# Rescheduling the start-up weight splits of the shared experts onto ScalarE/VectorE, and splitting the first unit's sample loads between the SP and ACT queues

A Trainium2 kernel in raw Bass, reviewed for correctness before it was run.

## The reference

~~~python
import numpy as np
import jax
import jax.numpy as jnp
def _softmax(x, axis=-1):
    return jax.nn.softmax(x, axis=axis)
def _gelu(x):
    return jax.nn.gelu(x, approximate=True)
def _silu(x):
    return jax.nn.silu(x)
def _sigmoid(x):
    return jax.nn.sigmoid(x)
def _layernorm(x, axis=-1, eps=1e-05):
    m = jnp.mean(x, axis=axis, keepdims=True)
    v = jnp.var(x, axis=axis, keepdims=True)
    return (x - m) / jnp.sqrt(v + eps)
def _scatter_add(tgt, idx, src, axis=0):
    return tgt.at[idx].add(src)
def _segment_sum(src, seg, n):
    return jax.ops.segment_sum(src, seg, n)
kernel_name = 'mk_cond_resid_d2_seqx_r4_6b2098'
def setup_inputs(seed: int=0):
    np.random.seed(seed)
    _w = jnp.asarray
    def _rec_inputs():
        import jax
        import jax.numpy as jnp
        _rk = jax.random.key(seed)
        x = -0.0003929 + 0.9999 * jax.random.normal(jax.random.fold_in(_rk, 1), (128, 64, 256), jnp.float32)
        _lenS = 64 - jax.random.randint(jax.random.fold_in(_rk, 7), (128,), 0, max(1, 64 // 4) + 1, jnp.int32)
        _lenS2 = 64 - jax.random.randint(jax.random.fold_in(_rk, 8), (128,), 0, max(1, 64 // 4) + 1, jnp.int32)
        itok_B_0_2 = jax.random.randint(jax.random.fold_in(_rk, 11), (128,), 0, 3, jnp.int32)
        condB_zX = jax.random.uniform(jax.random.fold_in(_rk, 12), (128,), jnp.float32, 0.0, 0.983423)
        condB_zY = jax.random.uniform(jax.random.fold_in(_rk, 13), (128,), jnp.float32, 0.0, 0.979075)
        condB_zR = jax.random.uniform(jax.random.fold_in(_rk, 14), (128,), jnp.float32, 0.0, 0.9968)
        return (x, itok_B_0_2, condB_zX, condB_zY, condB_zR)
    x, itok_B_0_2, condB_zX, condB_zY, condB_zR = _rec_inputs()
    def _L0_cond_setup():
        import jax, jax.numpy as jnp
        import numpy as np
        B, S, D, F, E = (8, 512, 256, 1024, 5)
        def _dense(x, wi_, wo_):
            return jax.nn.relu(x @ wi_) @ wo_
        key = jax.random.key(seed)
        ks = jax.random.split(key, 9)
        sc = 0.02
        return {'hidden_states': jax.random.normal(ks[0], (B, S, D), jnp.float32), 'type_label': jax.random.randint(ks[1], (B,), 0, E, jnp.int32), 'wi': jax.random.normal(ks[2], (E, D, F), jnp.float32) * sc, 'wo': jax.random.normal(ks[3], (E, F, D), jnp.float32) * sc, 'swi': jax.random.normal(ks[4], (2, D, F), jnp.float32) * sc, 'swo': jax.random.normal(ks[5], (2, F, D), jnp.float32) * sc, 'g1': jax.random.normal(ks[6], (3 * D, D), jnp.float32) * sc, 'g2': jax.random.normal(ks[7], (D, 3), jnp.float32) * sc}
    _L0_cond_all = _L0_cond_setup()
    _L0_cond_in = {k: v for k, v in _L0_cond_all.items() if k in ('wi', 'wo', 'swi', 'swo', 'g1', 'g2')}
    del _L0_cond_all
    def _L1_cond_setup():
        import jax, jax.numpy as jnp
        import numpy as np
        key = jax.random.key(seed)
        k1, k2, k3, k4 = jax.random.split(key, 4)
        B, H, W = (64, 256, 256)
        return {'y': jax.random.uniform(k1, (B, H, W), dtype=jnp.float32), 'zX': jax.random.uniform(k2, (B, 1), dtype=jnp.float32), 'zY': jax.random.uniform(k3, (B, 1), dtype=jnp.float32), 'zR': jax.random.uniform(k4, (B, 1), dtype=jnp.float32), 'dx': 1, 'dy': 1}
    _L1_cond_all = _L1_cond_setup()
    _L1_cond_in = {k: v for k, v in _L1_cond_all.items() if k in ()}
    del _L1_cond_all
    return {'x': x, 'itok_B_0_2': itok_B_0_2, 'condB_zX': condB_zX, 'condB_zY': condB_zY, 'condB_zR': condB_zR, 'L0_cond_wi': _L0_cond_in['wi'], 'L0_cond_wo': _L0_cond_in['wo'], 'L0_cond_swi': _L0_cond_in['swi'], 'L0_cond_swo': _L0_cond_in['swo'], 'L0_cond_g1': _L0_cond_in['g1'], 'L0_cond_g2': _L0_cond_in['g2']}
def reference(x, itok_B_0_2, condB_zX, condB_zY, condB_zR, L0_cond_wi, L0_cond_wo, L0_cond_swi, L0_cond_swo, L0_cond_g1, L0_cond_g2):
    import jax
    import jax.numpy as jnp
    def _L0_cond_ref(hidden_states, type_label, wi, wo, swi, swo, g1, g2):
        import jax, jax.numpy as jnp
        import numpy as np
        B, S, D, F, E = (8, 512, 256, 1024, 5)
        def _dense(x, wi_, wo_):
            return jax.nn.relu(x @ wi_) @ wo_
        x = hidden_states
        s0 = _dense(x, swi[0], swo[0])
        s1 = _dense(x, swi[1], swo[1])
        wi_sel = wi[type_label]
        wo_sel = wo[type_label]
        h = jax.nn.relu(jnp.einsum('bsd,bdf->bsf', x, wi_sel))
        eo = jnp.einsum('bsf,bfd->bsd', h, wo_sel)
        gate_in = jnp.concatenate([eo[:, 0], s0[:, 0], s1[:, 0]], axis=-1)
        w = jax.nn.softmax(jax.nn.relu(gate_in @ g1) @ g2, axis=-1)
        w = w[:, :, None, None]
        return eo * w[:, 0] + s0 * w[:, 1] + s1 * w[:, 2]
    def _L1_cond_ref(y, zX, zY, zR, dx, dy):
        import jax, jax.numpy as jnp
        import numpy as np
        yp_x = jnp.pad(y, ((0, 0), (0, 0), (1, 1)), mode='reflect')
        lap_x = (yp_x[:, :, :-2] - 2.0 * y + yp_x[:, :, 2:]) / (dx * dx)
        yp_y = jnp.pad(y, ((0, 0), (1, 1), (0, 0)), mode='reflect')
        lap_y = (yp_y[:, :-2, :] - 2.0 * y + yp_y[:, 2:, :]) / (dy * dy)
        du_dt = zX[:, :, None] * lap_x + zY[:, :, None] * lap_y + zR[:, :, None] * y * (1.0 - y)
        return du_dt
    x = x + _L0_cond_ref(x, itok_B_0_2, L0_cond_wi, L0_cond_wo, L0_cond_swi, L0_cond_swo, L0_cond_g1, L0_cond_g2)
    x = x + _L1_cond_ref(x, condB_zX[:, None], condB_zY[:, None], condB_zR[:, None], 1, 1)
    return x
_drawn_inputs = setup_inputs
def setup_inputs(seed=0):
    import zlib
    import numpy as np
    out = dict(_drawn_inputs(seed))
    spreads = {}
    factors = {'L0_cond_g1': 8.0, 'L0_cond_g2': 8.0}
    for name, (base, spread) in spreads.items():
        noise = np.random.default_rng([zlib.crc32(name.encode()), seed]).standard_normal(out[name].shape)
        drawn = base * np.exp(spread * noise) if base else spread * noise
        out[name] = jnp.asarray(drawn.astype(out[name].dtype))
    for name, factor in factors.items():
        out[name] = (out[name] * factor).astype(out[name].dtype)
    return out
~~~

## The kernel before

This version passed the check below.

Parts that the change does not touch are left out, as marked.

~~~python
from contextlib import ExitStack
import concourse.bass as bass
from concourse import mybir
F32 = mybir.dt.float32
F32R = mybir.dt.float32r
I32 = mybir.dt.int32
ALU = mybir.AluOpType
ACT = mybir.ActivationFunctionType
AX_X = mybir.AxisListType.X
NS, S, D, F, E = 128, 64, 256, 1024, 5
NC = F // 128
NBIG, NSMALL = 14, 7
NU = NBIG + NSMALL
NSLOT = 8 * NBIG + 4 * NSMALL
NT = NS // 8
HRING = 3
NH = 4
LAG = 2
ROWS_AT = 3
LAST_ORDER = (0, 3, 1, 2)
PRE, EXP, SH = "pre", "exp", "sh"
PASSES = ([(PRE, i) for i in range(2)] + [(EXP, u) for u in range(NU)] +
          [(SH, 2 * t + b) for t in range(NT) for b in range(2)])
FIRST = 2 + NU
NP = len(PASSES)
CHUNKS = [(n, c) for n in range(NP) for c in range(NC)]
G = len(CHUNKS)
def width(n):
    kind, i = PASSES[n]
    return 128 if kind == PRE else 512 if kind == SH or i < NBIG else 256
def blocks(n):
    return width(n) // 128
# ... lines 33 to 37 left out
ACC = {}
# ... lines 39 to 43 left out
def tile_parts(n, c):
    if n == 0 or n >= FIRST - 1:
        return []
    tile = tile_of(n) + 1
    big = tile <= NBIG
    if c == 4:
        return [(tile, 0 if big else None)]
    return [(tile, 1)] if c == 5 and big else []
T_ORDER = ["counts"]
for _n, _c in CHUNKS:
    if (_n, _c) == (0, ROWS_AT):
        T_ORDER.append("rows")
    T_ORDER += tile_parts(_n, _c)
    if (_n, _c) == (2, 6):
        T_ORDER.append("gate s")
    if (_n, _c) == (FIRST, 6):
        T_ORDER.append("gate e")
    if (_n, _c) == (FIRST, 7):
        T_ORDER.append("hidden")
    if (_n, _c) == (FIRST + 1, 0):
        T_ORDER.append("logits")
    if (_n, _c) == (FIRST + 1, 1):
        T_ORDER.append("spread")
T_AT = {key: i + 1 for i, key in enumerate(T_ORDER)}
XT_ORDER = [key for key in T_ORDER if isinstance(key, tuple)]
XT_AT = {key: i + 1 for i, key in enumerate(XT_ORDER)}
def next_tile(n, c):
    if c != 4 or n < FIRST - 1 or n >= NP - 2:
        return None
    if n == FIRST - 1:
        return 0
    t, b = PASSES[n][1] // 2, PASSES[n][1] % 2
    return t + 1 if b == 1 else None
LAST_PASS = {tile_of(n): n for n in range(NP)}
def tile_last(tile):
    return (tile, 1) if (tile, 1) in T_AT else (tile, None)
SHARED_CUTS = {(0, 0): (0, 0), (0, 2): (0, 2), (0, 4): (0, 1), (0, 6): (0, 3), (0, 7): (1, 0), (1, 1): (1, 1),
               (1, 2): (1, 2), (1, 3): (1, 3)}
UNIT_CUTS = {(1, 5): [(2, 0)], (1, 6): [(2, 2)], (2, 1): [(2, 1)]}
POOL_CUTS = ((0, 0), (0, 2))
def cuts_at(n, c):
    if (n, c) in SHARED_CUTS:
        return [SHARED_CUTS[n, c]]
    if (n, c) in UNIT_CUTS:
        return UNIT_CUTS[n, c]
    out = []
    if 2 <= n < 1 + NU and c in (2, 3, 5, 6):
        out.append((n + 1, {2: 0, 3: 2, 5: 1, 6: 3}[c]))
    if (n, c) == (2, 2):
        out.append((2, 3))
    return out
CUT_ORDER = [k for n, c in CHUNKS for k in cuts_at(n, c)]
CUT_HI = {k: i + 1 for i, k in enumerate(CUT_ORDER)}
CUT_LO = {k: i + 1 for i, k in enumerate([k for k in CUT_ORDER if k not in POOL_CUTS])}
CUT_LO_POOL = {k: i + 1 for i, k in enumerate(POOL_CUTS)}
def slots_of(u):
    return (8 * u, 8) if u < NBIG else (8 * NBIG + 4 * (u - NBIG), 4)
class Tally:
    def __init__(self, sem):
        self.sem = sem
        self.n = 0
    def up(self, k=1):
        self.n += k
        return self.sem, k
def cond_resid_program(nc, x, itok, zx, zy, zr, wi, wo, swi, swo, g1, g2, out):
    eo_d = nc.dram_tensor("eo_scratch", (NS + NSLOT, S, D), F32, kind="Internal").ap()
    ctx = ExitStack()
    with ctx:
        def sb(name, shape, dt=F32, c=ctx):
            return c.enter_context(nc.sbuf_tensor(name, shape, dt))
        def sem(name):
            return ctx.enter_context(nc.semaphore(name))
        SWH = [sb(f"swh{i}", [128, 2, F], F32R) for i in range(2)]
        SWL = [sb(f"swl{i}", [128, 2, F], F32R) for i in range(2)]
        SWO = [sb(f"swo{i}", [128, NC, 2 * D], F32R) for i in range(2)]
        HH = sb("hh", [128, NH, 512], F32R)
        HL = sb("hl", [128, NH, 512], F32R)
        XH = [sb(f"xh{i}", [128, 1024], F32R) for i in range(2)]
        XL = [sb(f"xl{i}", [128, 1024], F32R) for i in range(2)]
        XF = sb("xf", [128, 2, 128])
        HF = sb("hf", [128, NH, 128])
        XS = [sb(f"xs{i}", [128, 4, D]) for i in range(2)]
        EO = [sb(f"eo{i}", [128, 4, D]) for i in range(2)]
# ... lines 127 to 144 left out
        rowf = sb("rowf", [1, 2, NSLOT])
        tab = sb("tab", [1, 3, NSLOT], I32)
        S01 = sb("s01", [128, 2, D])
        gT = sb("gT", [128, 6, 128])
# ... lines 149 to 151 left out
        WB = sb("wb", [128, 6, NT])
        NZ = sb("nz", [128, NT])
        C2 = sb("c2", [128, NT])
        with ExitStack() as early:
            EWH = [sb(f"ewh{i}", [128, 2, F], F32R, early) for i in range(2)]
            EWL = [sb(f"ewl{i}", [128, 2, F], F32R, early) for i in range(2)]
            EWO = [sb(f"ewo{i}", [128, NC, 2 * D], F32R, early) for i in range(2)]
            RW = [sb(f"rw{i}", [128, 1024], F32, early) for i in range(4)]
        EI = [sb(f"ei{i}", [128, 4, D]) for i in range(2)]
        Y = [sb(f"y{i}", [128, 6, D]) for i in range(2)]
        SS = sb("ss", [128, 4, D])
        QQ = sb("qq", [128, 4, D])
        OT = [sb(f"ot{i}", [128, 4, D]) for i in range(2)]
# ... lines 165 to 170 left out
        hbank = [ctx.enter_context(nc.psum_tensor(f"hbank{i}", [128, 512], F32)) for i in range(HRING)]
        tbank = ctx.enter_context(nc.psum_tensor("tbank", [128, 512], F32))
        acc = [ctx.enter_context(nc.psum_tensor(f"acc{i}", [128, 512], F32)) for i in range(4)]
# ... lines 174 to 177 left out
        acc_done = sem("acc_done")
        acc_hi = sem("acc_hi")
        acc_free = sem("acc_free")
        t_prod = sem("t_prod")
        t_hi = sem("t_hi")
        t_free = sem("t_free")
        x0_prod = sem("x0_prod")
        x0_done = sem("x0_done")
        w_in = [[sem(f"w_in{i}{p}") for p in range(4)] for i in range(2)]
        u_in = [sem(f"u_in{p}") for p in range(4)]
        w_hi = sem("w_hi")
        w_lo = sem("w_lo")
        w_lo_pool = sem("w_lo_pool")
        xb_in = [sem(f"xb_in{i}") for i in range(2)]
        xz_done = sem("xz_done")
        xt_hi = sem("xt_hi")
        xt_lo = sem("xt_lo")
        x_in = [sem(f"x_in{i}") for i in range(2)]
        eo_out = [sem(f"eo_out{i}") for i in range(2)]
        dve_seq = sem("dve_seq")
        quad = sem("quad")
        gate_exp = sem("gate_exp")
        consts = sem("consts")
        lapx = sem("lapx")
        itok_in = sem("itok_in")
# ... lines 203 to 208 left out
        XB, XZ = RW[0:2], RW[2]
# ... lines 210 to 220 left out
        def weight_set(n):
            kind, i = PASSES[n]
            return 2 + i if kind == EXP else i % 2
        def raw(ws, p):
            flat = (QQ, OT[0], EO[1], EO[0])[p][:].rearrange("q j d -> q (j d)") if ws == 1 else RW[p][:]
            return flat.rearrange("q (k f) -> q k f", k=2) if p < 2 else flat.rearrange("q (c d) -> q c d", c=4)
        def cut_parts(ws, p):
            wh, wl, woc = weights(ws)
            if p < 2:
                return wh[:, :, p * 512:(p + 1) * 512], wl[:, :, p * 512:(p + 1) * 512]
            cs = slice((p - 2) * 4, (p - 1) * 4)
            return woc[:, cs, 0:D], woc[:, cs, D:2 * D]
        def cut_done(ws, p):
            return (w_lo_pool, CUT_LO_POOL[ws, p]) if (ws, p) in POOL_CUTS else (w_lo, CUT_LO[ws, p])
        def piece_src(a, b, p):
            return a[:, :, p * 512:(p + 1) * 512] if p < 2 else b[:, (p - 2) * 4:(p - 1) * 4, :]
        def h_free(g):
            n, c = CHUNKS[g]
            if c == NC - 1:
                return acc_done, ACC[n, list(block_order(n))[-1]]
            return h_used, g + 1 - n
        def inner(t):
            return Y[t % 2][:, 1:5, :]
        def out_rows(a, t):
            return a[8 * t:8 * t + 8, :, :].rearrange("b (p j) d -> (b p) (j d)", j=4)
        x_slot = [0, 0]
        X_VAL = {}
# ... lines 248 to 251 left out
        ST_VAL = {}
# ... lines 253 to 255 left out
        AT = {}
        block = ctx.enter_context(nc.Block())
        @block.vector
        def _(e):
            V = Tally(dve_seq)
# ... lines 261 to 264 left out
            e.wait_ge(consts, 1)
            e.tensor_scalar(pid[:, 1:2], pid[:, 0:1], 7, None, ALU.bitwise_and).then_inc(*V.up())
            e.tensor_scalar(pid[:, 2:3], pid[:, 0:1], 3, None, ALU.logical_shift_right).then_inc(*V.up())
            e.wait_ge(dve_seq, V.n)
            e.tensor_copy(pidf[:], pid[:]).then_inc(*V.up())
# ... lines 270 to 280 left out
            e.wait_ge(consts, 3)
            e.tensor_scalar(oneh[:], rowi[:, 0:E], cols[:, 2:3], None, ALU.is_equal).then_inc(*V.up())
            AT["oneh"] = V.n
            e.wait_ge(t_prod, T_AT["counts"])
            e.tensor_copy(rows6[:, 5, :], tbank[:, 0:E]).then_inc(*V.up())
            e.wait_ge(dve_seq, V.n)
            e.tensor_scalar(ci[:, 0, :], tbank[:, E:2 * E], 3.0, None, ALU.add).then_inc(t_free, 1)
            e.wait_ge(x0_prod, 1)
            e.tensor_copy(XF[:].rearrange("p k n -> p (k n)"), acc[1][:, 0:256]).then_inc(x0_done, 1)
            e.wait_ge(t_free, T_AT["counts"])
            e.tensor_scalar(ci[:, 1, :], ci[:, 0, :], 2, None, ALU.logical_shift_right).then_inc(*V.up())
            e.tensor_scalar(ci[:, 2, :], ci[:, 0, :], 3, None, ALU.logical_shift_right).then_inc(*V.up())
            e.wait_ge(dve_seq, V.n)
            e.tensor_copy(rows6[:, 0:2, :], ci[:, 1:3, :]).then_inc(*V.up())
# ... lines 295 to 309 left out
            def own_rank():
                e.wait_ge(dve_seq, V.n)
                e.tensor_copy(ranki[:, 0:1], rank).then_inc(*V.up())
                e.wait_ge(dve_seq, V.n)
                e.tensor_scalar(ranki[:, 1:2], ranki[:, 0:1], 2, None, ALU.logical_shift_right).then_inc(*V.up())
                e.wait_ge(dve_seq, V.n)
                e.tensor_copy(T(4), ranki[:, 1:2]).then_inc(*V.up())
# ... lines 317 to 320 left out
                e.wait_ge(dve_seq, V.n)
                e.tensor_tensor(T(8), T(6), T(7), ALU.subtract).then_inc(*V.up())
            def own_slot():
                e.scalar_tensor_tensor(T(9), pairs, 2.0, T(4), ALU.mult, ALU.is_gt).then_inc(*V.up())
# ... lines 325 to 330 left out
                e.wait_ge(dve_seq, V.n)
                e.tensor_scalar(msel[:], rowi[:], T(12), None, ALU.is_equal).then_inc(*V.up())
                AT["msel"] = V.n
            def slot_table():
                e.wait_ge(t_prod, T_AT["rows"])
                e.tensor_copy(rowf[:].rearrange("p a n -> p (a n)"), tbank[0:1, 0:2 * NSLOT]).then_inc(*V.up())
                e.tensor_copy(tab[:, 2, :], tbank[0:1, 2 * NSLOT:3 * NSLOT]).then_inc(t_free, 1)
                e.wait_ge(dve_seq, V.n)
                e.tensor_copy(tab[:, 0, :], rowf[:, 0, :]).then_inc(*V.up())
                AT["samples"] = V.n
                e.wait_ge(consts, 7)
                e.scalar_tensor_tensor(rowf[:, 1, :], rowf[:, 1, :], 0.5, outdef[:],
                                       ALU.is_lt, ALU.mult).then_inc(*V.up())
                e.wait_ge(dve_seq, V.n)
                e.tensor_tensor(tab[:, 1, :], rowf[:, 0, :], rowf[:, 1, :], ALU.add).then_inc(*V.up())
                AT["targets"] = V.n
            def tile_low(tile, k):
                hi, lo = unit_cols(XH[tile % 2]), unit_cols(XL[tile % 2])
                e.wait_ge(t_hi, XT_AT[tile, k])
                if k is None:
                    e.tensor_tensor(lo[:, :, 0:256], tbank[:].rearrange("p (k n) -> p k n", k=2),
                                    hi[:, :, 0:256].bitcast(F32), ALU.subtract).then_inc(t_free, 1)
                else:
                    e.tensor_tensor(lo[:, k, :], tbank[:], hi[:, k, :].bitcast(F32),
                                    ALU.subtract).then_inc(t_free, 1)
            def turn_tile(t):
                if t == 0:
# ... lines 358 to 362 left out
            def tile_low_whole(t):
                tile = 1 + NU + t
                e.wait_ge(xt_hi, t + 1)
                e.tensor_tensor(XL[tile % 2][:], XZ[:], XH[tile % 2][:].bitcast(F32), ALU.subtract).then_inc(xt_lo, 1)
            def gate_masks():
                e.tensor_scalar(mask16[:], rowi[:, 0:NT], pidf[:, 2:3], None, ALU.is_equal).then_inc(*V.up())
                e.tensor_scalar(selb[:], b8[:], pidf[:, 1:2], None, ALU.is_equal).then_inc(*V.up())
                e.wait_ge(z_in, 48)
                e.wait_ge(dve_seq, V.n)
                for a in range(3, 6):
                    e.tensor_scalar(wx[:, a, :], mask16[:], vals[:, a:a + 1], None, ALU.mult).then_inc(*V.up())
            def gate_softmax():
                e.wait_ge(t_prod, T_AT["logits"])
                e.tensor_copy(sm[:, 0:3], tbank[:, 0:3]).then_inc(t_free, 1)
                e.wait_ge(t_free, T_AT["logits"])
                e.tensor_reduce(sm[:, 3:4], sm[:, 0:3], AX_X, ALU.max).then_inc(*V.up())
                e.wait_ge(dve_seq, V.n)
                e.tensor_scalar(sm[:, 4:5], sm[:, 3:4], -1.0, None, ALU.mult).then_inc(*V.up())
                AT["minus max"] = V.n
                e.wait_ge(gate_exp, 1)
# ... lines 383 to 385 left out
                e.wait_ge(dve_seq, V.n)
                e.tensor_scalar(vals[:, 0:3], sm[:, 5:8], sm[:, 9:10], None, ALU.mult).then_inc(*V.up())
                e.wait_ge(dve_seq, V.n)
                for a in range(3):
                    e.tensor_scalar(wx[:, a, :], mask16[:], vals[:, a:a + 1], None, ALU.mult).then_inc(*V.up())
                AT["gates"] = V.n
            def gate_spread():
                e.wait_ge(t_prod, T_AT["spread"])
                e.tensor_copy(WB[:].rearrange("p a t -> p (a t)"), tbank[:, 0:6 * NT]).then_inc(t_free, 1)
                e.wait_ge(t_free, T_AT["spread"])
                e.tensor_scalar(NZ[:], WB[:, 5, :], -1.0, None, ALU.mult).then_inc(*V.up())
                e.tensor_tensor(C2[:], WB[:, 3, :], WB[:, 4, :], ALU.add).then_inc(*V.up())
                e.wait_ge(dve_seq, V.n)
# ... lines 399 to 402 left out
            def hidden_low(g):
# ... lines 404 to 406 left out
                if PASSES[n][0] == PRE:
                    e.wait_ge(h_prod, g + 1)
                    if g >= NH:
                        e.wait_ge(*h_free(g - NH))
                    e.tensor_scalar(HF[:, g % NH, :], bank[:, 0:128], 0.0, None, ALU.max).then_inc(h_lo, 1)
                    return
                e.wait_ge(h_hi, g + 1 - 2 * NC)
                e.scalar_tensor_tensor(HL[:, g % NH, 0:w], bank[:, 0:w], 0.0, HH[:, g % NH, 0:w].bitcast(F32),
                                       ALU.max, ALU.subtract).then_inc(h_lo, 1)
            def evacuate(n):
                kind, i = PASSES[n]
# ... lines 418 to 421 left out
                for j in block_order(n):
# ... lines 423 to 431 left out
                    if n == NP - 1:
# ... lines 433 to 436 left out
                        AT["last", j] = V.n
            def cut_low(ws, p):
                hi, lo = cut_parts(ws, p)
                e.wait_ge(w_hi, CUT_HI[ws, p])
                e.tensor_tensor(lo, raw(ws, p), hi.bitcast(F32), ALU.subtract).then_inc(w_lo, 1)
            def residual(t):
                tile = 1 + NU + t
                e.wait_ge(ei_in[t % 2], 16 * (t // 2 + 1))
                e.wait_ge(x_in[tile % 2], X_VAL[tile])
                e.wait_ge(dve_seq, V.n)
                e.scalar_tensor_tensor(inner(t), EI[t % 2][:], WB[:, 0, t:t + 1], XS[tile % 2][:],
# ... lines 448 to 455 left out
            def lap_x(t):
                y = inner(t)
                e.wait_ge(dve_seq, V.n)
                e.tensor_tensor(SS[:, :, 1:D - 1], y[:, :, 0:D - 2], y[:, :, 2:D], ALU.add).then_inc(*V.up())
                e.tensor_scalar(SS[:, :, 0:D:D - 1], y[:, :, 1:D:D - 3], 2.0, None, ALU.mult).then_inc(*V.up())
            def react(t):
                e.wait_ge(quad, t + 1)
# ... lines 463 to 497 left out
            for g in range(G + LAG):
# ... lines 499 to 501 left out
                if g < G:
                    for tile, k in tile_parts(n, c):
                        tile_low(tile, k)
                    if next_tile(n, c) is not None:
                        turn_tile(next_tile(n, c))
                    if next_tile(n, c - 1) is not None:
                        tile_low_whole(next_tile(n, c - 1))
                if (n, c) == (2, 6):
                    e.wait_ge(t_prod, T_AT["gate s"])
                    e.tensor_copy(gT[:, 2:6, :].rearrange("p a n -> p (a n)"), tbank[:]).then_inc(t_free, 1)
                if (n, c) == (FIRST, 3):
                    gate_masks()
                if (n, c) == (FIRST, 6):
                    e.wait_ge(t_prod, T_AT["gate e"])
                    e.tensor_copy(gT[:, 0:2, :].rearrange("p a n -> p (a n)"), tbank[:, 0:256]).then_inc(t_free, 1)
                if (n, c) == (FIRST, 7):
                    e.wait_ge(t_prod, T_AT["hidden"])
                    e.tensor_scalar(z1[:].rearrange("p a n -> p (a n)"), tbank[:, 0:256], 0.0, None,
                                    ALU.max).then_inc(t_free, 1)
                if (n, c) == (FIRST + 1, 0):
                    gate_softmax()
                if (n, c) == (FIRST + 1, 1):
                    gate_spread()
                if g < G:
                    hidden_low(g)
                if (n, c) == (0, 0):
                    first_units()
                if (n, c) == (0, 1):
                    own_rank()
                if (n, c) == (0, 2):
                    own_slot()
                if g >= LAG and CHUNKS[g - LAG][1] == NC - 1:
                    evacuate(CHUNKS[g - LAG][0])
                if g < G:
                    for ws, p in cuts_at(n, c):
                        if (ws, p) not in POOL_CUTS:
                            cut_low(ws, p)
                if FIRST <= n < NP:
                    t, b = PASSES[n][1] // 2, PASSES[n][1] % 2
                    if b == 1 and c == 2:
                        residual(t)
                    if b == 1 and c == 3:
                        add_shared(t, 0)
                    if b == 0 and t >= 1:
                        if c == 1:
                            add_shared(t - 1, 1)
                        if c == 2:
                            lap_x(t - 1)
                        if c == 3:
# ... lines 551 to 559 left out
        def _(e):
# ... lines 561 to 564 left out
            e.wait_ge(consts, 5)
            e.wait_ge(x_in[0], X_VAL[0])
            e.transpose(acc[1][:, 0:128], XS[0][:, 0, 0:128], ident[:])
            e.transpose(acc[1][:, 128:256], XS[0][:, 0, 128:256], ident[:]).then_inc(x0_prod, 1)
            def slot_rows():
                e.wait_ge(t_free, T_AT["rows"] - 1)
                e.wait_ge(dve_seq, AT["msel"])
                for a in range(2):
# ... lines 573 to 575 left out
            def transposes(tile, k):
                src = XS[tile % 2]
                e.wait_ge(t_free, T_AT[tile, k] - 1)
                e.wait_ge(x_in[tile % 2], X_VAL[tile])
                if k is None:
                    for kk, j in ((0, 0), (0, 1), (1, 0)):
                        e.transpose(tbank[:, kk * 256 + j * 128:kk * 256 + (j + 1) * 128],
# ... lines 583 to 588 left out
            def gate_hidden():
                e.wait_ge(t_free, T_AT["hidden"] - 1)
                e.wait_ge(g_in, 32)
                for m in range(2):
# ... lines 593 to 596 left out
            def first_product(g):
# ... lines 598 to 613 left out
                if PASSES[n][0] == EXP:
                    xh, xl = ([unit_cols(a[tile % 2])[:, k, 0:w] for k in range(2)] for a in (XH, XL))
                    to = bank[:, 0:w]
                    if c == 0:
                        e.wait_ge(t_free, T_AT[tile_last(tile)])
                else:
                    xh, xl = ([tile_cols(a[tile % 2], k) for k in range(2)] for a in (XH, XL))
# ... lines 621 to 657 left out
            for g in range(G + LAG):
# ... lines 659 to 664 left out
                if (n, c) == (2, 6):
                    e.wait_ge(t_free, T_AT["gate s"] - 1)
                    e.wait_ge(acc_free, ACC[1, 0])
                    for a in range(2):
# ... lines 669 to 672 left out
                if (n, c) == (FIRST, 6):
                    e.wait_ge(t_free, T_AT["gate e"] - 1)
                    e.wait_ge(e0_in, 16)
                    e.transpose(tbank[:, 0:128], E0[:, 0:128], ident[:])
# ... lines 677 to 679 left out
                if (n, c) == (FIRST + 1, 0):
                    e.wait_ge(t_free, T_AT["logits"] - 1)
                    e.matmul(tbank[:, 0:3], z1[:, 0, :], g2s[:, 0, :], start=True, stop=False)
                    e.matmul(tbank[:, 0:3], z1[:, 1, :], g2s[:, 1, :], start=False, stop=True).then_inc(t_prod, 1)
                if (n, c) == (FIRST + 1, 1):
                    e.wait_ge(t_free, T_AT["spread"] - 1)
                    e.wait_ge(dve_seq, AT["gates"])
                    e.matmul(tbank[:, 0:6 * NT], selb[:], wx[:].rearrange("p a t -> p (a t)"), start=True,
                             stop=True).then_inc(t_prod, 1)
                if g < G:
                    first_product(g)
                if g >= LAG:
                    second_product(g - LAG)
        @block.scalar
        def _(e):
            e.dma_start(itk[:], col(itok)).then_inc(itok_in, 16)
            def tile_high(tile, k):
                hi = unit_cols(XH[tile % 2])
                e.wait_ge(t_prod, T_AT[tile, k])
                if tile >= 3:
                    e.wait_ge(h_prod, (LAST_PASS[tile - 2] + 1) * NC)
                if k is None:
                    e.activation(hi[:, :, 0:256], tbank[:].rearrange("p (k n) -> p k n", k=2),
                                 ACT.Copy).then_inc(t_hi, 1)
                else:
                    e.activation(hi[:, k, :], tbank[:], ACT.Copy).then_inc(t_hi, 1)
            def tile_high_whole(t):
                tile = 1 + NU + t
                e.wait_ge(xz_done, t + 1)
                e.wait_ge(h_prod, (LAST_PASS[tile - 2] + 1) * NC)
                e.activation(XH[tile % 2][:], XZ[:], ACT.Copy).then_inc(xt_hi, 1)
            def hidden_high(g):
                n, c = CHUNKS[g]
                w = width(n)
                e.wait_ge(h_prod, g + 1)
                if g >= 2 * NC + NH:
                    e.wait_ge(*h_free(g - NH))
                e.activation(HH[:, g % NH, 0:w], hbank[g % HRING][:, 0:w], ACT.Relu).then_inc(h_hi, 1)
            def evacuate(n):
                kind, i = PASSES[n]
                for j in block_order(n):
# ... lines 721 to 729 left out
                    if j == 0 and t == 0:
                        e.wait_ge(eo_out[b], ST_VAL[NU - 1 if (NU - 1) % 2 == b else NU - 2])
                        e.wait_ge(t_free, T_AT["spread"])
                    if j == 0 and t >= 1:
                        e.wait_ge(dve_seq, AT["shared", t - 1, b])
                    e.wait_ge(acc_done, ACC[n, j])
                    e.activation(EO[b][:, j, :], acc[j][:, 0:D], ACT.Copy,
                                 scale=WB[:, 1 + b, t:t + 1]).then_inc(acc_hi, 1)
            def cut_high(ws, p):
                if ws < 2:
                    e.wait_ge(w_in[ws][p], 16)
                else:
                    e.wait_ge(u_in[p], 16 * (ws - 1))
                    if ws >= 4:
                        e.wait_ge(acc_done, ACC[ws - 2, blocks(ws - 2) - 1])
                e.activation(cut_parts(ws, p)[0], raw(ws, p), ACT.Copy).then_inc(w_hi, 1)
            def quadratic(t):
                e.wait_ge(dve_seq, AT["shared", t, 1])
                if t == 0:
                    e.wait_ge(dve_seq, AT["wb"])
                if t >= 1:
                    e.wait_ge(dve_seq, AT["result", t - 1])
                e.activation(QQ[:], inner(t), ACT.Identity, scale=NZ[:, t:t + 1], bias=C2[:, t:t + 1]).then_inc(quad, 1)
            for g in range(G + LAG):
                n, c = CHUNKS[g] if g < G else (NP, g - G)
                if g < G:
                    for tile, k in tile_parts(n, c):
                        tile_high(tile, k)
                    if next_tile(n, c) is not None:
                        tile_high_whole(next_tile(n, c))
                if (n, c) == (FIRST + 1, 0):
                    e.wait_ge(dve_seq, AT["minus max"])
                    e.activation(sm[:, 5:8], sm[:, 0:3], ACT.Exp, bias=sm[:, 4:5]).then_inc(gate_exp, 1)
                if g < G and PASSES[n][0] != PRE:
                    hidden_high(g)
                if g >= LAG and CHUNKS[g - LAG][1] == NC - 1 and PASSES[CHUNKS[g - LAG][0]][0] != PRE:
                    evacuate(CHUNKS[g - LAG][0])
                if g < G:
                    for ws, p in cuts_at(n, c):
                        cut_high(ws, p)
                if FIRST < n < NP and PASSES[n][1] % 2 == 0 and c == 2:
                    quadratic(PASSES[n][1] // 2 - 1)
            t = NT - 1
            for j in LAST_ORDER:
                e.wait_ge(dve_seq, AT["last", j])
                e.wait_ge(dve_seq, AT["result", t - 1])
                e.activation(QQ[:, j, :], inner(t)[:, j, :], ACT.Identity, scale=NZ[:, t:t + 1],
                             bias=C2[:, t:t + 1]).then_inc(quad, 1)
        @block.gpsimd
        def _(e):
            reg = e.alloc_register("expert")
            e.iota(pid[:, 0:1], [[1, 1]], base=0, channel_multiplier=1).then_inc(consts, 1)
            e.memset(ones[:], 1.0).then_inc(consts, 1)
# ... lines 783 to 789 left out
            e.iota(b8[:], [[1, 8], [0, 16]], base=0, channel_multiplier=0,
                   allow_small_or_imprecise_dtypes=True).then_inc(consts, 1)
            e.iota(outdef[:], [[1, NSLOT]], base=NS, channel_multiplier=0,
                   allow_small_or_imprecise_dtypes=True).then_inc(consts, 1)
            def load_unit(u, pieces):
                ws = 2 + u
                e.reg_load(reg, tab[0:1, 2, slots_of(u)[0]:slots_of(u)[0] + 1])
                v = e.snap(reg, min_val=0, max_val=E - 1)
                a = wi[bass.ds(v, 1), :, :].rearrange("a (k p) f -> p (a k) f", p=128)
                b = wo[bass.ds(v, 1), :, :].rearrange("a (c p) d -> p (a c) d", p=128)
                for p in pieces:
                    e.wait_ge(*cut_done(0 if ws == 2 else ws - 1, p))
                    if ws == 2:
                        g = 3 if p in (0, 2) else 7
                        if p < 2:
                            e.wait_ge(h_prod, g + 1)
                        else:
                            e.wait_ge(*h_free(g))
                    e.dma_start(raw(ws, p), piece_src(a, b, p)).then_inc(u_in[p], 16)
            for ws, p in POOL_CUTS:
                hi, lo = cut_parts(ws, p)
                e.wait_ge(w_hi, CUT_HI[ws, p])
                e.tensor_tensor(lo, raw(ws, p), hi.bitcast(F32), ALU.subtract).then_inc(w_lo_pool, 1)
            e.wait_ge(t_free, T_AT["rows"])
            e.wait_ge(dve_seq, AT["samples"])
            load_unit(0, (0, 2, 1))
            load_unit(0, (3,))
            for u in range(1, NU):
                load_unit(u, (0, 2, 1, 3))
            t = NT - 1
            for j in LAST_ORDER:
                y = inner(t)[:, j, :]
                e.wait_ge(dve_seq, AT["last", j])
                e.wait_ge(dve_seq, AT["result", t - 1])
                e.tensor_tensor(SS[:, j, 1:D - 1], y[:, 0:D - 2], y[:, 2:D], ALU.add).then_inc(lapx, 1)
                e.tensor_tensor(SS[:, j, 0:D:D - 1], y[:, 1:D:D - 3], y[:, 1:D:D - 3], ALU.add).then_inc(lapx, 1)
        @block.sync
        def _(e):
            regs = [e.alloc_register(f"sample{k}") for k in range(4)]
            def table_value(row, slot, k, hi):
                e.reg_load(regs[k], tab[0:1, row, slot:slot + 1])
                return e.snap(regs[k], min_val=0, max_val=hi)
            def load_unit_x(u):
                tile = 1 + u
                s0, k = slots_of(u)
                if tile == 2:
                    e.wait_ge(x0_prod, 1)
                if tile >= 3:
                    e.wait_ge(t_prod, T_AT[tile_last(tile - 2)])
                for b in range(k):
                    v = table_value(0, s0 + b, b % 4, NS - 1)
                    e.dma_start(XS[tile % 2][b:128:k, 0:k // 2, :],
                                x[bass.ds(v, 1), :, :].rearrange("a (p j) d -> (a p) j d", p=128 // k)) \
                        .then_inc(x_in[tile % 2], 16)
            def store_unit(u):
                s0, k = slots_of(u)
                n = 2 + u
                e.wait_ge(acc_free, ACC[n, blocks(n) - 1])
                for b in range(k):
                    v = table_value(1, s0 + b, b % 4, NS + NSLOT - 1)
                    e.dma_start(eo_d[bass.ds(v, 1), :, :].rearrange("a (p j) d -> (a p) j d", p=128 // k),
                                EO[u % 2][b:128:k, 0:k // 2, :]).then_inc(eo_out[u % 2], 16)
            def load_tile_x(t):
                tile = 1 + NU + t
                if t < 2:
                    e.wait_ge(t_prod, T_AT[tile_last(tile - 2)])
                else:
                    e.wait_ge(dve_seq, AT["residual", t - 2])
                e.dma_start(XS[tile % 2][:].rearrange("p j d -> p (j d)"), out_rows(x, t)).then_inc(x_in[tile % 2], 16)
            def load_tile_blocks(t):
                if t == 0:
# ... lines 861 to 866 left out
                for q in range(4):
                    rows = x[8 * t + 2 * q:8 * t + 2 * q + 2, :, :].rearrange("b (m j) (k d) -> (b m) (j k) d", j=4, k=2)
                    for a in range(4):
                        e.dma_start(to[32 * a:32 * a + 32, :, 32 * q:32 * q + 32],
                                    rows[:, :, 32 * a:32 * a + 32]).then_inc(xb_in[t % 2], 16)
            def load_tile_eo(t):
                if t >= 2:
# ... lines 874 to 883 left out
            def reflected(t):
                y = Y[t % 2]
                e.wait_ge(halo_in[t % 2], 96 * (t // 2) + 64)
                e.dma_start(y[0:128:16, 0, :], y[0:128:16, 2, :]).then_inc(halo_in[t % 2], 16)
                e.dma_start(y[15:128:16, 5, :], y[15:128:16, 3, :]).then_inc(halo_in[t % 2], 16)
            e.dma_start(XS[0][:, 0, :], x[:, 0, :]).then_inc(x_in[0], 16)
            for i in range(2):
                for p in (0, 2, 1, 3):
                    src = piece_src(swi[i].rearrange("(k p) f -> p k f", p=128),
                                    swo[i].rearrange("(c p) d -> p c d", p=128), p)
                    e.dma_start(raw(i, p), src).then_inc(w_in[i][p], 16)
            e.wait_ge(t_free, T_AT["rows"])
            e.wait_ge(dve_seq, AT["samples"])
            load_unit_x(0)
            load_unit_x(1)
            for a, z in enumerate((zx, zy, zr)):
                e.dma_start(vals[:, 3 + a:4 + a], col(z)).then_inc(z_in, 16)
            e.dma_start(g2s[:], g2.rearrange("(k p) d -> p k d", p=128)).then_inc(g_in, 16)
            e.wait_ge(dve_seq, AT["targets"])
            for u in range(NU):
                if u + 2 < NU:
                    load_unit_x(u + 2)
                elif u + 2 == NU:
                    load_tile_x(0)
                if u == NU - 1:
                    load_tile_blocks(0)
# ... lines 910 to 913 left out
            e.wait_ge(eo_out[1], ST_VAL[NU - 2 if NU % 2 else NU - 1])
            e.dma_start(E0[:], eo_d[0:NS, 0, :]).then_inc(e0_in, 16)
            e.dma_start(g1s[:], g1.rearrange("(k p) d -> p k d", p=128)).then_inc(g_in, 16)
            load_tile_eo(0)
# ... lines 918 to 942 left out
_INS = ["x", "itok_B_0_2", "condB_zX", "condB_zY", "condB_zR", "L0_cond_wi", "L0_cond_wo", "L0_cond_swi",
        "L0_cond_swo", "L0_cond_g1", "L0_cond_g2"]
def kernel(**inputs):
# ... lines 946 to 950 left out
    for name in _INS:
        a = np.ascontiguousarray(inputs[name])
        arrays[f"in_{name}"] = a
        args.append(nc.dram_tensor(f"in_{name}", a.shape, mybir.dt.from_np(a.dtype), kind="ExternalInput").ap())
    args.append(nc.dram_tensor("out_0", (NS, S, D), F32, kind="ExternalOutput").ap())
# ... lines 956 to 959 left out
~~~

## The change

The change shortens the start of the pipeline. The two PRE passes run on the raw fp32 shared weights, so the hi/lo split of shared set 1 is not needed until the shared passes. Its four cuts therefore move from passes 0–1 into passes 2–3, and all cuts run on ScalarE and VectorE under one `w_lo` count, which frees GpSimd to start fetching expert weights. The eight sample loads of the first unit are also shared between SP (even) and ACT (odd) so that they are issued sooner.

~~~diff
--- before.py
+++ after.py
@@ -76,27 +76,18 @@
     return t + 1 if b == 1 else None
 LAST_PASS = {tile_of(n): n for n in range(NP)}
 def tile_last(tile):
     return (tile, 1) if (tile, 1) in T_AT else (tile, None)
-SHARED_CUTS = {(0, 0): (0, 0), (0, 2): (0, 2), (0, 4): (0, 1), (0, 6): (0, 3), (0, 7): (1, 0), (1, 1): (1, 1),
-               (1, 2): (1, 2), (1, 3): (1, 3)}
-UNIT_CUTS = {(1, 5): [(2, 0)], (1, 6): [(2, 2)], (2, 1): [(2, 1)]}
-POOL_CUTS = ((0, 0), (0, 2))
+FIRST_CUTS = {(0, 2): (0, 0), (0, 3): (0, 2), (0, 5): (0, 1), (0, 7): (0, 3), (1, 5): (2, 0), (1, 6): (2, 2),
+              (2, 1): (2, 1), (2, 2): (2, 3), (2, 4): (1, 3), (2, 7): (1, 2), (3, 1): (1, 0), (3, 4): (1, 1)}
 def cuts_at(n, c):
-    if (n, c) in SHARED_CUTS:
-        return [SHARED_CUTS[n, c]]
-    if (n, c) in UNIT_CUTS:
-        return UNIT_CUTS[n, c]
-    out = []
+    out = [FIRST_CUTS[n, c]] if (n, c) in FIRST_CUTS else []
     if 2 <= n < 1 + NU and c in (2, 3, 5, 6):
         out.append((n + 1, {2: 0, 3: 2, 5: 1, 6: 3}[c]))
-    if (n, c) == (2, 2):
-        out.append((2, 3))
     return out
 CUT_ORDER = [k for n, c in CHUNKS for k in cuts_at(n, c)]
 CUT_HI = {k: i + 1 for i, k in enumerate(CUT_ORDER)}
-CUT_LO = {k: i + 1 for i, k in enumerate([k for k in CUT_ORDER if k not in POOL_CUTS])}
-CUT_LO_POOL = {k: i + 1 for i, k in enumerate(POOL_CUTS)}
+CUT_LO = CUT_HI
 def slots_of(u):
     return (8 * u, 8) if u < NBIG else (8 * NBIG + 4 * (u - NBIG), 4)
 class Tally:
     def __init__(self, sem):
@@ -186,9 +177,8 @@
         w_in = [[sem(f"w_in{i}{p}") for p in range(4)] for i in range(2)]
         u_in = [sem(f"u_in{p}") for p in range(4)]
         w_hi = sem("w_hi")
         w_lo = sem("w_lo")
-        w_lo_pool = sem("w_lo_pool")
         xb_in = [sem(f"xb_in{i}") for i in range(2)]
         xz_done = sem("xz_done")
         xt_hi = sem("xt_hi")
         xt_lo = sem("xt_lo")
@@ -230,9 +220,9 @@
                 return wh[:, :, p * 512:(p + 1) * 512], wl[:, :, p * 512:(p + 1) * 512]
             cs = slice((p - 2) * 4, (p - 1) * 4)
             return woc[:, cs, 0:D], woc[:, cs, D:2 * D]
         def cut_done(ws, p):
-            return (w_lo_pool, CUT_LO_POOL[ws, p]) if (ws, p) in POOL_CUTS else (w_lo, CUT_LO[ws, p])
+            return w_lo, CUT_LO[ws, p]
         def piece_src(a, b, p):
             return a[:, :, p * 512:(p + 1) * 512] if p < 2 else b[:, (p - 2) * 4:(p - 1) * 4, :]
         def h_free(g):
             n, c = CHUNKS[g]
@@ -533,10 +523,9 @@
                 if g >= LAG and CHUNKS[g - LAG][1] == NC - 1:
                     evacuate(CHUNKS[g - LAG][0])
                 if g < G:
                     for ws, p in cuts_at(n, c):
-                        if (ws, p) not in POOL_CUTS:
-                            cut_low(ws, p)
+                        cut_low(ws, p)
                 if FIRST <= n < NP:
                     t, b = PASSES[n][1] // 2, PASSES[n][1] % 2
                     if b == 1 and c == 2:
                         residual(t)
@@ -691,8 +680,9 @@
                 if g >= LAG:
                     second_product(g - LAG)
         @block.scalar
         def _(e):
+            regs = [e.alloc_register(f"first{k}") for k in range(4)]
             e.dma_start(itk[:], col(itok)).then_inc(itok_in, 16)
             def tile_high(tile, k):
                 hi = unit_cols(XH[tile % 2])
                 e.wait_ge(t_prod, T_AT[tile, k])
@@ -742,8 +732,16 @@
                     e.wait_ge(u_in[p], 16 * (ws - 1))
                     if ws >= 4:
                         e.wait_ge(acc_done, ACC[ws - 2, blocks(ws - 2) - 1])
                 e.activation(cut_parts(ws, p)[0], raw(ws, p), ACT.Copy).then_inc(w_hi, 1)
+            def first_samples():
+                e.wait_ge(t_free, T_AT["rows"])
+                e.wait_ge(dve_seq, AT["samples"])
+                for b in range(1, 8, 2):
+                    e.reg_load(regs[b // 2], tab[0:1, 0, b:b + 1])
+                    v = e.snap(regs[b // 2], min_val=0, max_val=NS - 1)
+                    e.dma_start(XS[1][b:128:8, :, :], x[bass.ds(v, 1), :, :].rearrange("a (p j) d -> (a p) j d", p=16)) \
+                        .then_inc(x_in[1], 16)
             def quadratic(t):
                 e.wait_ge(dve_seq, AT["shared", t, 1])
                 if t == 0:
                     e.wait_ge(dve_seq, AT["wb"])
@@ -766,8 +764,10 @@
                     evacuate(CHUNKS[g - LAG][0])
                 if g < G:
                     for ws, p in cuts_at(n, c):
                         cut_high(ws, p)
+                if (n, c) == (0, NC - 1):
+                    first_samples()
                 if FIRST < n < NP and PASSES[n][1] % 2 == 0 and c == 2:
                     quadratic(PASSES[n][1] // 2 - 1)
             t = NT - 1
             for j in LAST_ORDER:
@@ -805,12 +805,8 @@
                             e.wait_ge(h_prod, g + 1)
                         else:
                             e.wait_ge(*h_free(g))
                     e.dma_start(raw(ws, p), piece_src(a, b, p)).then_inc(u_in[p], 16)
-            for ws, p in POOL_CUTS:
-                hi, lo = cut_parts(ws, p)
-                e.wait_ge(w_hi, CUT_HI[ws, p])
-                e.tensor_tensor(lo, raw(ws, p), hi.bitcast(F32), ALU.subtract).then_inc(w_lo_pool, 1)
             e.wait_ge(t_free, T_AT["rows"])
             e.wait_ge(dve_seq, AT["samples"])
             load_unit(0, (0, 2, 1))
             load_unit(0, (3,))
@@ -828,16 +824,16 @@
             regs = [e.alloc_register(f"sample{k}") for k in range(4)]
             def table_value(row, slot, k, hi):
                 e.reg_load(regs[k], tab[0:1, row, slot:slot + 1])
                 return e.snap(regs[k], min_val=0, max_val=hi)
-            def load_unit_x(u):
+            def load_unit_x(u, part=None):
                 tile = 1 + u
                 s0, k = slots_of(u)
                 if tile == 2:
                     e.wait_ge(x0_prod, 1)
                 if tile >= 3:
                     e.wait_ge(t_prod, T_AT[tile_last(tile - 2)])
-                for b in range(k):
+                for b in part or range(k):
                     v = table_value(0, s0 + b, b % 4, NS - 1)
                     e.dma_start(XS[tile % 2][b:128:k, 0:k // 2, :],
                                 x[bass.ds(v, 1), :, :].rearrange("a (p j) d -> (a p) j d", p=128 // k)) \
                         .then_inc(x_in[tile % 2], 16)
@@ -893,9 +889,9 @@
                                     swo[i].rearrange("(c p) d -> p c d", p=128), p)
                     e.dma_start(raw(i, p), src).then_inc(w_in[i][p], 16)
             e.wait_ge(t_free, T_AT["rows"])
             e.wait_ge(dve_seq, AT["samples"])
-            load_unit_x(0)
+            load_unit_x(0, range(0, 8, 2))
             load_unit_x(1)
             for a, z in enumerate((zx, zy, zr)):
                 e.dma_start(vals[:, 3 + a:4 + a], col(z)).then_inc(z_in, 16)
             e.dma_start(g2s[:], g2.rearrange("(k p) d -> p k d", p=128)).then_inc(g_in, 16)
~~~

## The check

The check is the build for the chip, then a run in the instruction-level simulator with its race detector on. The run must end, and the outputs must be finite and agree with the reference within bounds. The ways it can end:

A. it passes
B. a data race: two accesses to the same memory (SBUF, PSUM or DRAM) that nothing orders, a PSUM bank conflict among them
C. a semaphore race: a wait that different increments can meet, or an increment or clear that is not ordered with a wait and can change what the wait sees
D. deadlock or hang: instructions wait on each other for ever, whether the build finds the cycle, the simulator stops, or the run times out
E. NaN or inf turns up in an output or on the way
F. wrong values: finite, but they differ from the reference by more than the check allows
G. a read of memory that was never written or still holds another tile's data, or an access out of bounds
H. the build refuses the kernel: no space, an operand or instruction that the hardware rules do not allow, or a check of the builder such as low-precision accumulation
I. the chip stops the program with an error

## The review, before the run

**Raw staging of shared set 1 (highest risk).** `raw(1, p)` is `(QQ, OT[0], EO[1], EO[0])[p]`. These are borrowed buffers, so each delayed cut must run before its lender is written.

- `EO[0]`, piece (1,3), is cut at (2,4). The first write is `evacuate(2)` on ACT at step (3,1), behind `acc_done` of pass 2. That needs `hidden_low` of (2,7), which follows the DVE cut. Safe.
- `EO[1]`, piece (1,2), is cut at (2,7). The first write is `evacuate(3)` at (4,1). Safe.
- `QQ` and `OT[0]`, pieces (1,0) and (1,1), are now cut at (3,1) and (3,4). Their names first appear as targets in the shared passes, but they are allocated after `with ExitStack() as early` closes and so reuse its bytes.

Offsets per partition from the start of that region, with in-order allocation:

- Early: `EWH` 0–16384, `EWL[0]` 16384–24576, `EWL[1]` 24576–32768, then `EWO` and `RW`.
- Late: `EI` 0–8192, `Y` 8192–20480, `SS` 20480–24576, `QQ` 24576–28672, `OT[0]` 28672–32768.

`QQ` plus `OT[0]` is exactly `EWL[1]`. Without reuse, the visible large buffers (about 115 KiB, then 80 early and 36 late) exceed the 224 KiB the Trainium skill's SBUF page gives per partition, so the overlay is real. The lines of `weights` are left out, but two alternating sets put ws=2 in set 0 and ws=3 in set 1.

`cuts_at` still emits (3,0) at (2,2) and (3,1) at (2,5). Their `cut_low` writes fill `EWL[1][:, :, 0:512]` and then `[512:1024]`. By (3,1) all of `QQ` and `OT[0]` holds the low residue of unit 1's `wi`. The old table cut (1,0) at (0,7) and (1,1) at (1,1), before those writes.

`cut_high(1, 0)` then reads that residue as `swi[1]`, and `SWH[1]`/`SWL[1]` receive numbers orders of magnitude too small. In the shared passes s1 is nearly zero. True s1 has a standard deviation near 0.14, and the gate scales it by about a third on average. The stencil carries the loss along with x, leaving an error of several percent in the output.

**Would it show as a race first?** No.

- PE's PRE reads of `QQ`/`OT[0]` end before DVE passes `h_prod` for (1,7), and the (2,2) write comes later. The load DMAs precede those PE reads.
- On ACT, `evacuate(2)` at (3,1) waits for pass 2's `acc_done` before the cuts of that step. That follows DVE's (3,0) and (3,1) writes through `hidden_low(2,7)`.
- The next `EWL[1]` write is (5,0) at (4,2), behind `w_hi`.

Every access is ordered and every byte is written and finite.

**Cut counters.** `CUT_LO = CUT_HI`. The order is (0,0)=1, (0,2)=2, (0,1)=3, (0,3)=4, (2,0)=5, (2,2)=6, (2,1)=7, (2,3)=8, (3,0)=9. ACT and DVE walk the same list. `load_unit` waits on these values before refilling `RW`. Safe.

**x_in[1].** Four SP and four ACT DMAs add 8 × 16 = 128, as before. They write disjoint partitions `b:128:8`. Tile 3's loads wait on tile 1's transposes, which needed all 128. Safe.

**Deadlock.** `first_samples` runs at (0,7) and waits for the slot table, whose DVE and PE work does not depend on later ACT work. PE first needs tile 1 at (1,4). Besides the slot table, GpSimd waits for cuts 1–4 and pass-0 products before unit 0. Safe.

**Build, shapes, registers.** The ACT load has 16 partitions × 4 × 256 on both sides. Reloading SP registers 0 and 2 alternately is in program order. `part or range(k)` sees a non-empty range.

**Least trust:** FIRST_CUTS entries `(3, 1): (1, 0)` and `(3, 4): (1, 1)` against the `QQ`/`OT[0]`–`EWL[1]` overlay.

A 6%, B 6%, C 1%, D 2%, E 1%, F 78%, G 4%, H 1%, I 1%.

Forecast: F.

## The result

The version read memory that it had not written, or went out of bounds.

~~~text
RuntimeError: Attempt to read data for sbuf tensor qq (id: 67) accessed memory that's potentially conflicting with
  - ewl1 (line 104, 
~~~

## The repair

A later version passed the same check. Against the failing version:

~~~diff
--- before.py
+++ after.py
@@ -71,20 +71,20 @@
     if c != 4 or n < FIRST - 1 or n >= NP - 2:
         return None
     if n == FIRST - 1:
         return 0
     t, b = PASSES[n][1] // 2, PASSES[n][1] % 2
     return t + 1 if b == 1 else None
 LAST_PASS = {tile_of(n): n for n in range(NP)}
 def tile_last(tile):
     return (tile, 1) if (tile, 1) in T_AT else (tile, None)
-FIRST_CUTS = {(0, 2): (0, 0), (0, 3): (0, 2), (0, 5): (0, 1), (0, 7): (0, 3), (1, 5): (2, 0), (1, 6): (2, 2),
-              (2, 1): (2, 1), (2, 2): (2, 3), (2, 4): (1, 3), (2, 7): (1, 2), (3, 1): (1, 0), (3, 4): (1, 1)}
+FIRST_CUTS = {(0, 2): (0, 0), (0, 4): (0, 2), (0, 5): (0, 1), (0, 6): (0, 3), (0, 7): (1, 0), (1, 1): (1, 1), (1, 5): (2, 0),
+              (1, 6): (2, 2), (2, 1): (2, 1), (2, 2): (2, 3), (2, 4): (1, 3), (2, 7): (1, 2)}
 def cuts_at(n, c):
     out = [FIRST_CUTS[n, c]] if (n, c) in FIRST_CUTS else []
     if 2 <= n < 1 + NU and c in (2, 3, 5, 6):
         out.append((n + 1, {2: 0, 3: 2, 5: 1, 6: 3}[c]))
     return out
 CUT_ORDER = [k for n, c in CHUNKS for k in cuts_at(n, c)]
 CUT_HI = {k: i + 1 for i, k in enumerate(CUT_ORDER)}
 CUT_LO = CUT_HI
 def slots_of(u):
~~~

## Why

**The fault.** Two new entries of `FIRST_CUTS` cause it: `(3, 1): (1, 0)` and `(3, 4): (1, 1)`. They postpone the reads of `raw(1, 0)` and `raw(1, 1)`, and `raw` stages those pieces in borrowed tensors: `(QQ, OT[0], EO[1], EO[0])[p]`.

`QQ` and `OT[0]` are allocated after `with ExitStack() as early:` has closed, so they reuse the early weight buffers' bytes. Per partition, from the start of that region:

- Early: `EWH` 0–16384, `EWL[0]` 16384–24576, `EWL[1]` 24576–32768.
- Late: `EI` 0–8192, `Y` 8192–20480, `SS` 20480–24576, `QQ` 24576–28672, `OT[0]` 28672–32768.

`QQ` and `OT[0]` are therefore the two halves of `EWL[1]`. The printed part of the tool message names `qq` and, as the first entry of its list, `ewl1`.

**Order of events.**

1. The sync engine loads `swi[1]` into `QQ` and `OT[0]` at start-up.
2. `cuts_at` yields weight set 3 during pass 2: (3,0) at (2,2) and (3,1) at (2,5). VectorE's `cut_low` writes the low parts into `EWL[1]`. Piece 0 fills columns 0:512 of both k rows, which is half of `QQ` and half of `OT[0]`. Piece 1 fills the other halves.
3. At (3,1) ScalarE's `cut_high(1, 0)` runs `e.activation(cut_parts(ws, p)[0], raw(ws, p), ACT.Copy)` on `QQ`. Those bytes now belong to `ewl1`, and the simulator refuses the read.

The earlier table cut (1,0) at (0,7) and (1,1) at (1,1), before any write to `EWL[1]`.

**The repair.** Entries `(0, 7): (1, 0)` and `(1, 1): (1, 1)` restore the old places. VectorE's own reads of `QQ` and `OT[0]` then precede its (2,2) write through a chain of waits: PE waits for `h_lo`, ScalarE for `h_prod`, and VectorE's `hidden_low` for `h_hi`. ScalarE's reads precede it through `e.wait_ge(w_hi, CUT_HI[ws, p])`. The raw-weight reads of pass 1 end before it because `hidden_low` waits for `h_prod` over that pass. This is a cure: the data is consumed before its bytes are reused.

A dictionary key holds one cut, so (0,3) had to leave (0,7) and went to (0,6). Moving (0,2) from (0,3) to (0,4) only changes the spacing.

Cuts (1,3) and (1,2) stay late, at (2,4) and (2,7). Their stages `EO[0]` and `EO[1]` are allocated before the early block and are not in the overlay. The removal of GpSimd's cuts, `CUT_LO = CUT_HI`, `first_samples` and the split `load_unit_x` all survive in the passing version, so none of them is enough to fail the check.

**Not settled.** The message is cut short and names no reading instruction. That it was `cut_high(1, 0)` follows from the order above. The body of `weights` is left out, so its mapping of set 3 to `EWL[1]` is inferred from two alternating sets. The same conflict on `OT[0]` at (3,4) was not reached. Whether moving only the two entries, without the re-spacing of (0,2), would pass was not run.

## On a chip

Yes, by the code: nothing there stops the read, so `swi[1]` would be replaced by the low residue of unit 1's `wi`, and the second shared expert would come out finite but wrong with no error. This rests on the buffer overlay and the instruction order; no run on a chip is shown.

## The review in hindsight

The review found the cause. It computed that "`QQ` plus `OT[0]` is exactly `EWL[1]`", placed the overwriting cuts at (2,2) and (2,5) and the late read at (3,1), and named the right two table entries as least trusted. It then chose F and left G at 4%.

The answer "Would it show as a race first? No." agrees with the result, which is a refused read and not a race. The gap is that the section stopped at "Every access is ordered and every byte is written and finite." That tested only order and written bytes. It did not ask under which tensor's name the bytes had last been written.

The simulator refuses a read such as this activation's of bytes that belong to another tensor's data, and it does so when the read executes, long before outputs are compared. The review's own trace had the answer: a read through `qq` of bytes last written through `ewl1` is precisely that case. The predicted error of several percent was never reached.

## What to carry to other kernels

When a change delays the last read of a staged value, find every tensor that shares the stage's bytes, including those from a closed allocation scope, and check that something still orders the read before their next write to those bytes. Ordering a read after that write does not make it right: it fixes which wrong data is read. In this simulator, a read through one tensor's name of bytes last written through another's can stop the run at that read, as it did here, so it appears as a bad read rather than as wrong output.
